# Attention, NF4 feed-forward, selective scan and routed LoRA feed-forward, chained

A Trainium2 kernel in raw Bass, and a series of changes to it. Each change is traced through the code, then its result is given.

Five engine programs run one two-layer block on activations `X` that stay in one SBUF arena, and explicit semaphores order their steps. The attention stage walks `NG = 16` groups: the tensor engine makes scores and value sums in PSUM, the vector engine takes row maxima, the scalar engine does the exponentials, and small sync-queue DMAs move the split maxima from `MTS` into two extra rows of `QT`. Three more stages follow: a feed-forward with NF4 weights, a convolution and state scan over `UNITS = 256` units, and a low-rank expert feed-forward. PSUM banks are shared by several engines, so semaphores such as `rope_read`, `abs_done` and `mx_done` also decide who may touch a bank. The constant `STOP` selects after which stage the engine programs return and `X` is stored to `out`.

## The inputs

The reference program's inputs, by name, type and shape:

~~~text
L0_attn_x: float32 [2, 512, 512]
L0_attn_wq: float32 [512, 512]
L0_attn_bq: float32 [512]
L0_attn_wk: float32 [512, 128]
L0_attn_bk: float32 [128]
L0_attn_wv: float32 [512, 128]
L0_attn_bv: float32 [128]
L0_ffn_w1: float32 [1376, 512]
L0_ffn_w2: float32 [1376, 512]
L0_ffn_w3: float32 [512, 1376]
L1_attn_W_in: float32 [2048, 512]
L1_attn_conv_w: float32 [1024, 4]
L1_attn_conv_b: float32 [1024]
L1_attn_Wx: float32 [64, 1024]
L1_attn_dt_ln_w: float32 [32]
L1_attn_b_ln_w: float32 [16]
L1_attn_c_ln_w: float32 [16]
L1_attn_Wdt: float32 [1024, 32]
L1_attn_dt_bias: float32 [1024]
L1_attn_A: float32 [1024, 16]
L1_attn_D_param: float32 [1024]
L1_attn_W_out: float32 [512, 1024]
L1_ffn_base_w: float32 [512, 512]
L1_ffn_base_b: float32 [512]
L1_ffn_A: float32 [64, 512]
L1_ffn_B: float32 [16, 512, 64]
L1_ffn_router_w: float32 [16, 512]
~~~

## The kernel

This version passes the check below. Parts that the changes do not touch are left out, as marked.

~~~python
from contextlib import ExitStack
from fractions import Fraction
import numpy as np
import concourse.bass as bass
from concourse import mybir
F32 = mybir.dt.float32
BF16 = mybir.dt.bfloat16
U32 = mybir.dt.uint32
ALU = mybir.AluOpType
ACT = mybir.ActivationFunctionType
AXX = mybir.AxisListType.X
P = 128
NB, S, E = 2, 512, 512
NT = NB * S // P
TS_ = S // P
EC = E // P
BANK = 512
H, KV, HD = 32, 8, 16
REP = H // KV
GC = (REP + 1) * HD
QK = KV * GC
NG = NB * KV
PARTS = 6
KROWS = PARTS * HD
HF = 1376
NH = -(-HF // P)
BLK = 64
DI, NS, RK, KC = 1024, 16, 32, 4
DC = DI // P
SP_ = 80
UNITS = DC * NB * 4 * 4
NE, RR = 16, 64
LC = RR + NE
NF4 = np.array([-1.0, -0.6961928009986877, -0.5250730514526367, -0.39491748809814453, -0.28444138169288635,
                -0.18477343022823334, -0.09105003625154495, 0.0, 0.07958029955625534, 0.16093020141124725,
                0.24611230194568634, 0.33791524171829224, 0.44070982933044434, 0.5626170039176941,
                0.7229568362236023, 1.0], np.float32)
EDGES = (NF4[:-1] + NF4[1:]) * np.float32(0.5)
STEPS = NF4[1:] - NF4[:-1]
def sign_args():
    out = []
    for e in EDGES:
        up = np.nextafter(e, np.float32(np.inf))
        for s in (1.5, 1.25, 1.125, 1.75, 1.0625, 1.875, 1.375, 1.625):
            c = np.float32(-float(e) * s)
            for c in (c, np.nextafter(c, np.float32(-1e9)), np.nextafter(c, np.float32(1e9))):
                z = -Fraction(float(c)) / Fraction(s)
                if Fraction(float(e)) < z < Fraction(float(up)):
                    break
            else:
                continue
            break
        else:
            raise AssertionError("no scale separates the edge")
        out.append((s, float(c)))
    return out
SIGNS = sign_args()
CONSTS = {}
def constants():
    at, parts = 0, []
    def put(name, a):
        nonlocal at
        full = np.zeros((P, a.shape[1]), np.float32)
        full[:a.shape[0]] = a
        CONSTS[name] = (at, a.shape[1])
        parts.append(full)
        at += a.shape[1]
    p = np.arange(P)
    put("ident", np.eye(P, dtype=np.float32))
    put("spread", np.concatenate([((p[:, None] % 32) == (8 * s + p[None, :] // NS)) for s in range(4)], 1).astype(np.float32))
# ... lines 71 to 86 left out
    put("iota", np.tile(np.arange(NE, dtype=np.float32), (P, 1)))
    put("edge_bias", np.tile(np.array([c for _, c in SIGNS], np.float32), (P, 1)))
# ... lines 89 to 93 left out
CONST = constants()
def build(nc, STOP, x, cst, wqkv, bqkv, w1, w2, w3, w_in, conv, wx, lnw, wdt, acol, w_out, base_w, base_b, lora_a, lora_b, out):
    ctx = ExitStack()
    with ctx:
        sem = lambda name: ctx.enter_context(nc.semaphore(name))
        arena = ctx.enter_context(nc.sbuf_tensor("arena", [P, 53200], F32))
        psum = ctx.enter_context(nc.psum_tensor("psum", [P, 8 * BANK], F32))
        def at(off, n, rows=P):
            return arena[0:rows, off:off + n]
        def at16(off, n, rows=P):
            return arena[0:rows, off:off + n // 2].bitcast(BF16)
        def bank(b, n=1, rows=P):
            return psum[0:rows, b * BANK:(b + n) * BANK]
        X = at(0, NT * E).rearrange("p (i e) -> p i e", e=E)
        XNT = at(4096, EC * NB * S).rearrange("p (c t) -> p c t", c=EC)
        NCST = CONST.shape[1]
        C = at(8192, NCST)
# ... lines 111 to 114 left out
        MV = at(small + 48, 16).rearrange("p (i s) -> p i s", s=2)
        VARE = at(small + 64, 8)
        RSTD = at(small + 72, 8)
        identb = at16(small + 80, P)
        XN = at(small + 144, 2 * E).rearrange("p (k e) -> p k e", e=E)
# ... lines 120 to 122 left out
        WQ = at(o, EC * 768).rearrange("p (c n) -> p c n", c=EC); o += EC * 768
        BQ = at(o, 768, 1); o += 768
        R = at(o, NT * QK).rearrange("p (i n) -> p i n", i=NT); o += NT * QK
        V1 = at(o, NT * KV * 32).rearrange("p (i k d) -> p i k d", i=NT, k=KV); o += NT * KV * 32
        QC = at(o, QK).rearrange("p (h d) -> p h d", d=HD); o += QK
        QS = at(o, QK).rearrange("p (h d) -> p h d", d=HD); o += QK
        SKW = TS_ * 5 * KROWS
        SK = at16(o, 2 * SKW).rearrange("p (k t s q d) -> p k t s q d", k=2, t=TS_, s=5, d=HD)
        SKF = at16(o, 2 * SKW).rearrange("p (k t s c) -> p k t s c", k=2, t=TS_, s=5); o += SKW
        RES = at(o, TS_ * GC).rearrange("p (t s d) -> p t s d", t=TS_, d=HD); o += TS_ * GC
        LO = at16(o, TS_ * GC).rearrange("p (t s d) -> p t s d", t=TS_, d=HD); o += TS_ * GC // 2
        QT = at16(o, 4 * 5 * S).rearrange("p (k s t) -> p k s t", k=4, s=5); o += 4 * 5 * S // 2
        PR = at(o, 3 * REP * S).rearrange("p (k j t) -> p k j t", k=3, j=REP); o += 3 * REP * S
        OS = at(o, 2 * S).rearrange("p (k t) -> p k t", k=2); o += 2 * S
        MX = at(o, 32).rearrange("p (k t j) -> p k t j", k=2, t=TS_); o += 32
        MS = at16(o, 64).rearrange("p (k t m j) -> p k t m j", k=2, t=TS_, m=2)
        MSF = at16(o, 64).rearrange("p (k t c) -> p k t c", k=2, t=TS_); o += 32
        MTS = at16(o, 2 * S).rearrange("p (k t) -> p k t", k=2); o += S
        REC = at(o, 16).rearrange("p (t j) -> p t j", j=REP); o += 16
        TMP = at(o, TS_ * REP * HD).rearrange("p (t j d) -> p t j d", t=TS_, j=REP); o += TS_ * REP * HD
        assert o <= 41000, o
        o = R0
        HT = at(o, NH * NB * S).rearrange("p (h t) -> p h t", h=NH); o += NH * NB * S
        DQ3 = at(o, NH * E).rearrange("p (h e) -> p h e", h=NH); o += NH * E
        DQT = at(o, 2 * 2 * E).rearrange("p (k w c h) -> p k w c h", k=2, w=2, c=EC); o += 2 * 2 * E
        SG = at(o, NB * S); o += NB * S
# ... lines 149 to 152 left out
        AM = at(o, 4 * 16).rearrange("p (q n) -> p q n", q=4); o += 64
        AM3 = at(o, 4 * 86).rearrange("p (q n) -> p q n", q=4); o += 4 * 86
        NV = at(o, 2 * E); o += 2 * E
        NTB = at(o, 2 * 2 * E).rearrange("p (k n) -> p k n", k=2); o += 4 * E
        NACC = at(o, 2 * E); o += 2 * E
        DQ = at(o, 2 * 2 * E).rearrange("p (k w e) -> p k w e", k=2, w=2); o += 4 * E
# ... lines 159 to 161 left out
        WR = at(46504, 2 * 2 * E).rearrange("p (k w e) -> p k w e", k=2, w=2)
        WI = at(41000, EC * 2 * DI).rearrange("p (c n) -> p c n", c=EC)
        U = at(R0, DC * NB * S).rearrange("p (c t) -> p c t", c=DC)
        GS = at(R0 + 8192, DC * NB * S).rearrange("p (c t) -> p c t", c=DC)
        DU = at(R0 + 16384, DC * NB * S).rearrange("p (c t) -> p c t", c=DC)
        D = at(R0 + 24576, DC * NB * S).rearrange("p (c t) -> p c t", c=DC)
        CV = at(49192, 2 * NB * S).rearrange("p (k t) -> p k t", k=2)
        WX = at(51240, DC * SP_).rearrange("p (c n) -> p c n", c=DC)
        AC = at(51880, P)
        CP = at(52008, DC * 7).rearrange("p (c n) -> p c n", n=7)
        LW = at(52064, 1, SP_)
        WD = at(52065, DI, RK)
        o = R0 + 32768
        SS = at(o, NB * S, SP_)
        SQ = at(o + 1024, NB * S, SP_)
        RMS = at(o + 2048, NB * S, SP_)
        PN = at(o + 3072, NB * S, SP_)
        MXB = at(o + 1024, 2 * NB * S).rearrange("p (k t) -> p k t", k=2)
        BR = at(49192, NB * S)
        CR = at(50216, NB * S)
        GN, AN = 6, 3
        G = at(o, GN * S).rearrange("p (k t) -> p k t", k=GN)
        DA = at(o + GN * S, AN * S).rearrange("p (k t) -> p k t", k=AN)
        DB = at(o + (GN + AN) * S, 2 * S).rearrange("p (k t) -> p k t", k=2)
        HS = [at(51240, S), at(52065, S), at(52577, S)]
        YT = XN[:, 0, :]
        WO = at(4096, DC * E).rearrange("p (c n) -> p c n", c=DC)
        o = R0 + 16384
        BF = at(o, NE * RR * E // P).rearrange("p (c n) -> p c n", c=NE * RR // P); o += NE * RR * E // P
        BW = at(o, EC * E).rearrange("p (c n) -> p c n", c=EC); o += EC * E
        LA = at(o, EC * LC).rearrange("p (c n) -> p c n", c=EC); o += EC * LC
        BB = at(o, E, 1); o += E
        LG = at(o, NT * LC).rearrange("p (i n) -> p i n", i=NT); o += NT * LC
        PB = at(o, NT * NE).rearrange("p (i n) -> p i n", i=NT); o += NT * NE
# ... lines 196 to 199 left out
        IF = at(o, NT * 2).rearrange("p (i n) -> p i n", i=NT); o += NT * 2
        W12 = at(o, NT * 2).rearrange("p (i n) -> p i n", i=NT); o += NT * 2
        R8 = at(o, 4 * NT).rearrange("p (q i) -> p q i", q=4); o += 4 * NT
        Z = at(o, 2 * NE * RR).rearrange("p (k e r) -> p k e r", k=2, e=NE)
        ZF = at(o, 2 * NE * RR).rearrange("p (k c n) -> p k c n", k=2, c=8); o += 2 * NE * RR
        ZT = at(o, 2 * NE * RR).rearrange("p (k c n) -> p k c n", k=2, c=8); o += 2 * NE * RR
# ... lines 206 to 211 left out
        ln_var, ln_rstd, ln_xn, ln_tr, ln_ev = (sem(n) for n in ("ln_var", "ln_rstd", "ln_xn", "ln_tr", "ln_ev"))
        qkv_done, rope_read, rope_done, v_done = (sem(n) for n in ("qkv_done", "rope_read", "rope_done", "v_done"))
        sk_ready, sk_tr, qt_ev = (sem(n) for n in ("sk_ready", "sk_tr", "qt_ev"))
        max_ps, max_read, ms_ready, mt_tr, mt_ev, ld_rows = (
            sem(n) for n in ("max_ps", "max_read", "ms_ready", "mt_tr", "mt_ev", "ld_rows"))
        st_ps, exp_done, pv_done, os_ev, et_tr, et_used, x_attn = (
            sem(n) for n in ("st_ps", "exp_done", "pv_done", "os_ev", "et_tr", "et_used", "x_attn"))
# ... lines 219 to 222 left out
        u_ps, conv_done, u_done, g_ps, gs_done, ssm_ps, ss_ev, sq_done, ms_ps, rr_done, pn_done = (
            sem(n) for n in ("u_ps", "conv_done", "u_done", "g_ps", "gs_done", "ssm_ps", "ss_ev", "sq_done",
                             "ms_ps", "rr_done", "pn_done"))
        dt_ps, sp_done, mx_done, d_done, du_done, bc_ps, bc_ev = (
            sem(n) for n in ("dt_ps", "sp_done", "mx_done", "d_done", "du_done", "bc_ps", "bc_ev"))
        drep, durep, da_done, dbu_done, scan_done, g_done, ysum, y_read, y_done = (
            sem(n) for n in ("drep", "durep", "da_done", "dbu_done", "scan_done", "g_done", "ysum", "y_read", "y_done"))
        abs_done = sem("abs_done")
        wo_ps, x_scan = sem("wo_ps"), sem("x_scan")
        lg_ps, lg_ev, lg_sub, lg_exp, route_done, z_done, z_tr, z_ev, out_ps, out_done, st_out = (
# ... lines 233 to 235 left out
        ROWS_LD = 2 * REP * 16
        class Steps:
            def __init__(self, eng, s):
                self.eng, self.s, self.n = eng, s, 0
            def step(self, ins):
                self.n += 1
                ins.then_inc(self.s, 1)
                return self.n
            def wait(self, n=None):
                self.eng.wait_ge(self.s, self.n if n is None else n)
        block = ctx.enter_context(nc.Block())
        V, A, G_, T = nc.vector, nc.scalar, nc.gpsimd, nc.tensor
# ... lines 248 to 252 left out
        def _(sp):
# ... lines 254 to 258 left out
            sp.dma_start(X[:, TS_:NT, :], xv[:, TS_:NT, :]).then_inc(ld_x[1], 16)
            if STOP >= 2:
                sp.dma_start(W3F.rearrange("p (j n) -> p j n", j=2),
                             w3.rearrange("(j p r) h -> p j (r h)", p=P, r=2)).then_inc(ld_w3, 16)
            def load_w12(h):
                n = ht_rows(h)
                sp.dma_start(WR[0:n, h % 2, 0, :], w1[h * P:h * P + n, :]).then_inc(ld_w12[h % 2], 16)
                sp.dma_start(WR[0:n, h % 2, 1, :], w2[h * P:h * P + n, :]).then_inc(ld_w12[h % 2], 16)
            if STOP >= 2:
                load_w12(0)
                load_w12(1)
            if STOP >= 3:
                sp.dma_start(WX, wx.rearrange("(c p) n -> p c n", p=P)).then_inc(ld_scan, 16)
                sp.dma_start(AC, acol).then_inc(ld_scan, 16)
                sp.dma_start(CP, conv.rearrange("(c p) n -> p c n", p=P)).then_inc(ld_scan, 16)
                sp.dma_start(LW, lnw).then_inc(ld_scan, 16)
                sp.dma_start(WD, wdt).then_inc(ld_scan, 16)
            for g in range(NG):
                sp.wait_ge(mt_ev, g + 1)
                for m in range(2):
                    for j in range(REP):
                        sp.dma_start(QT[KROWS + m:KROWS + m + 1, g % 4, j, :],
                                     MTS[REP * m + j:REP * m + j + 1, g % 2, :]).then_inc(ld_rows, 16)
            if STOP >= 2:
                for h in range(2, NH):
                    sp.wait_ge(nf_v, h - 1)
                    load_w12(h)
            if STOP >= 3:
                sp.wait_ge(nf_v, NH)
                sp.wait_ge(w3_tr, NH)
                sp.dma_start(WI, w_in.rearrange("(c p) n -> p c n", p=P)).then_inc(ld_wi, 16)
                sp.wait_ge(g_ps, DC)
                sp.dma_start(WO, w_out.rearrange("(c p) n -> p c n", p=P)).then_inc(ld_wo, 16)
            if STOP >= 4:
                sp.wait_ge(ysum, UNITS)
                sp.wait_ge(dbu_done, UNITS)
# ... lines 295 to 298 left out
            ov = out.rearrange("(i p) e -> p i e", p=P)
            if STOP >= 4:
                for i in range(NT):
                    sp.wait_ge(out_done, i + 1)
                    sp.dma_start(ov[:, i, :], X[:, i, :]).then_inc(st_out, 16)
                sp.wait_ge(st_out, 16 * NT)
            else:
                s_, n_ = {1: (x_attn, NG), 2: (x_ffn, NT), 3: (x_scan, NT)}[STOP]
                sp.wait_ge(s_, n_)
                sp.dma_start(ov, X).then_inc(st_out, 16)
                sp.wait_ge(st_out, 16)
        @block.vector
        def _(dve):
# ... lines 312 to 341 left out
            def rope(i):
                base = (i % 2) * 2 * BANK
                dve.wait_ge(qkv_done, i + 1)
                ps = psum[:, base:base + QK].rearrange("p (h d) -> p h d", d=HD)
                t = i % TS_
# ... lines 347 to 350 left out
                own.step(V.tensor_tensor(QC, ps, cos, ALU.mult))
                V.tensor_tensor(QS, ps, sin, ALU.mult).then_inc(rope_read, 1)
                dve.wait_ge(rope_read, i + 1)
                r = R[:, i, :].rearrange("p (h d) -> p h d", d=HD)
                V.tensor_tensor(r[:, :, 0:HD // 2], QC[:, :, 0:HD // 2], QS[:, :, HD // 2:HD], ALU.subtract)
# ... lines 356 to 359 left out
            def row_max(g, t):
                if t == 0 and g >= 2:
                    dve.wait_ge(ms_ready, g - 1)
                for j in range(REP):
                    n = (g * TS_ + t) * REP + j
                    dve.wait_ge(max_ps, n + 1)
                    V.tensor_reduce(MX[:, g % 2, t, j:j + 1], bank(n % 2), AXX, ALU.max, negate=True)\
                     .then_inc(max_read, 1)
            def evac_stack(g, r):
                n = 3 * g + r
                dve.wait_ge(sk_tr, n + 1)
                w = 2 if r < 2 else 1
                V.tensor_copy(QT[0:KROWS, g % 4, 2 * r:2 * r + w, :],
                              bank(7)[0:KROWS].bitcast(BF16)[:, 0:w * S].rearrange("p (s t) -> p s t", s=w))\
                 .then_inc(qt_ev, 1)
# ... lines 375 to 388 left out
            for n in range(-3, NG + 1):
                for t in range(TS_):
# ... lines 391 to 394 left out
                    if 0 <= n - 1 and t == 3:
                        finish(n - 1)
            if STOP < 2:
                return
            dve.wait_ge(et_tr, NG)
# ... lines 400 to 410 left out
            def nf4(h):
# ... lines 412 to 430 left out
                def edge(i):
                    return own.step(V.tensor_scalar(NTB[0:n, i % 2, :], v, float(EDGES[i]), float(STEPS[i]),
                                                    ALU.is_gt, ALU.mult))
                edge(0)
                last = edge(1)
                own.wait(last)
                added = own.step(V.scalar_tensor_tensor(acc, NTB[0:n, 0, :], float(NF4[0]), NTB[0:n, 1, :],
                                                        ALU.add, ALU.add))
                own.wait(added)
# ... lines 440 to 454 left out
            def w3_finish(c):
                a, n = w3_cols(c)
                dve.wait_ge(w3_add, (len(EDGES) - 1) * (c + 1))
                k0 = float(np.float32(float(NF4[0]) + float(STEPS.astype(np.float64).sum()) / 2))
                b3 = lambda q: q.rearrange("p (b k) -> p b k", k=BLK)
                V.scalar_tensor_tensor(b3(W3F[:, a:a + n]), b3(W3A[:, c % 2, 0:n]), k0,
                                       AM3[:, 0, a // BLK:(a + n) // BLK].unsqueeze(2).broadcast_to([P, n // BLK, BLK]),
                                       ALU.add, ALU.mult).then_inc(w3_dq, 1)
            def hidden(h):
                n = ht_rows(h)
                dve.wait_ge(silu_done, h + 1)
                V.tensor_tensor(HT[0:n, h, :], SG[0:n], bank(4, 2)[0:n], ALU.mult).then_inc(ht_done, 1)
# ... lines 467 to 472 left out
            for i in range(NT):
                dve.wait_ge(y_ps, i + 1)
                V.tensor_tensor(X[:, i, :], X[:, i, :], bank(i % 2), ALU.add).then_inc(x_ffn, 1)
            if STOP < 3:
                return
            layernorm(2)
            dve.wait_ge(ld_scan, 16 * 5)
            for c in range(DC):
                dve.wait_ge(u_ps, c + 1)
                if c >= 2:
                    dve.wait_ge(u_done, c - 1)
                ps = bank(0, 2).rearrange("p (b t) -> p b t", b=NB)
                cv = CV[:, c % 2, :].rearrange("p (b t) -> p b t", b=NB)
                own.step(V.tensor_scalar(cv, ps, CP[:, c, KC - 1:KC], CP[:, c, KC:KC + 1], ALU.mult, ALU.add))
                for lag in range(1, KC):
                    own.wait()
                    ins = V.scalar_tensor_tensor(cv[:, :, lag:S], ps[:, :, 0:S - lag], CP[:, c, KC - 1 - lag:KC - lag],
                                                 cv[:, :, lag:S], ALU.mult, ALU.add)
                    if lag < KC - 1:
                        own.step(ins)
                    else:
                        ins.then_inc(conv_done, 1)
            dve.wait_ge(rr_done, 1)
            dve.wait_ge(ss_ev, 1)
            V.scalar_tensor_tensor(PN, SS, LW[:, 0:1], RMS, ALU.mult, ALU.mult).then_inc(pn_done, 1)
            dve.wait_ge(pn_done, 1)
            for c in range(DC):
                dve.wait_ge(abs_done, c + 1)
                if c >= 2:
                    dve.wait_ge(d_done, c - 1)
                V.tensor_scalar(MXB[:, c % 2, :], bank(2 * (c % 2), 2), CP[:, c, 5:6], 0.0, ALU.add, ALU.max)\
                 .then_inc(mx_done, 1)
                dve.wait_ge(mx_done, c + 1)
                dve.wait_ge(sp_done, c + 1)
                V.tensor_tensor(D[:, c, :], MXB[:, c % 2, :], CV[:, c % 2, :], ALU.add).then_inc(d_done, 1)
                dve.wait_ge(d_done, c + 1)
                V.tensor_tensor(DU[:, c, :], D[:, c, :], U[:, c, :], ALU.mult).then_inc(du_done, 1)
            dve.wait_ge(bc_ev, 2)
            def times_b(m):
                b = m // 16 % NB
                dve.wait_ge(durep, m + 1)
                if m >= 2:
                    dve.wait_ge(scan_done, m - 1)
                V.tensor_tensor(DB[:, m % 2, :], bank(4 + m % 3), BR[:, b * S:b * S + S], ALU.mult).then_inc(dbu_done, 1)
            def scan(m):
                dve.wait_ge(dbu_done, m + 1)
                dve.wait_ge(da_done, m + 1)
                if m >= 3:
                    dve.wait_ge(g_done, m - 2)
                V.tensor_tensor_scan(HS[m % 3], DA[:, m % AN, :], DB[:, m % 2, :], 0.0, ALU.mult, ALU.add)\
                 .then_inc(scan_done, 1)
            def gate(k):
                c, b = k // NB, k % NB
                dve.wait_ge(ysum, 16 * (k + 1))
                if k:
                    dve.wait_ge(y_done, k)
                V.scalar_tensor_tensor(YT, U[:, c, b * S:b * S + S], CP[:, c, 6:7], bank(7), ALU.mult, ALU.add)\
                 .then_inc(y_read, 1)
                dve.wait_ge(y_read, k + 1)
                g = GS[:, c, b * S:b * S + S]
                V.tensor_tensor(g, g, YT, ALU.mult).then_inc(y_done, 1)
# ... lines 534 to 541 left out
            for i in range(NT):
                dve.wait_ge(wo_ps, i + 1)
                V.tensor_tensor(X[:, i, :], X[:, i, :], bank(i % 2), ALU.add).then_inc(x_scan, 1)
            if STOP < 4:
                return
            layernorm(3)
# ... lines 548 to 585 left out
            def low_rank(i):
                if i >= 2:
                    dve.wait_ge(z_tr, i - 1)
                V.tensor_tensor(Z[:, i % 2], PB[:, i, :].unsqueeze(2).broadcast_to([P, NE, RR]),
                                LG[:, i, 0:RR].unsqueeze(1).broadcast_to([P, NE, RR]), ALU.mult).then_inc(z_done, 1)
# ... lines 591 to 597 left out
        def _(pool):
            own = Steps(pool, pool_step)
            def rstd(k):
                for half in range(2):
                    pool.wait_ge(ln_var, 2 * k + half + 1)
                    G_.tensor_tensor(RSTD[:, TS_ * half:TS_ * half + TS_], VARE[:, TS_ * half:TS_ * half + TS_],
                                     const("mhalf"), ALU.pow).then_inc(ln_rstd, 1)
# ... lines 605 to 631 left out
            def split_max(g):
                pool.wait_ge(max_read, TS_ * REP * (g + 1))
                if g >= 2:
                    pool.wait_ge(mt_tr, g - 1)
                own.step(G_.tensor_copy(MS[:, g % 2, :, 0, :], MX[:, g % 2]))
                own.wait()
                G_.tensor_tensor(MS[:, g % 2, :, 1, :], MX[:, g % 2], MS[:, g % 2, :, 0, :], ALU.subtract)\
                  .then_inc(ms_ready, 1)
            for n in range(-4, NG):
                if n + 4 < NG:
                    stack(n + 4)
                if 0 <= n + 2 < NG:
                    split_max(n + 2)
            if STOP < 2:
                return
            rstd(1)
            pool.wait_ge(am3_done, 1)
            for c in range(W3C):
# ... lines 650 to 657 left out
                for i in range(1, len(EDGES)):
# ... lines 659 to 662 left out
                    G_.tensor_tensor(acc, acc, W3T[:, i % 2, 0:n], ALU.add).then_inc(w3_add, 1)
            if STOP < 3:
                return
            rstd(2)
            for m in range(UNITS):
                b = m // 16 % NB
                pool.wait_ge(bc_ev, 2)
                pool.wait_ge(scan_done, m + 1)
                if m >= GN:
                    pool.wait_ge(ysum, m - GN + 1)
                G_.tensor_tensor(G[:, m % GN, :], HS[m % 3], CR[:, b * S:b * S + S], ALU.mult).then_inc(g_done, 1)
            if STOP < 4:
                return
            rstd(3)
        @block.scalar
        def _(act):
            own = Steps(act, act_step)
            def evac_ln(k):
                for i in range(NT):
                    act.wait_ge(ln_tr, NT * k + i + 1)
                    A.activation(XNT[:, :, i * P:i * P + P], bank(6 + i % 2).rearrange("p (c t) -> p c t", c=EC), ACT.Copy)\
                     .then_inc(ln_ev, 1)
            evac_ln(0)
            act.wait_ge(init_done, 4)
            for i in range(NT):
                act.wait_ge(rope_read, i + 1)
                base = (i % 2) * 2 * BANK + QK
                A.activation(V1[:, i, :, 0:HD], psum[:, base:base + KV * HD].rearrange("p (k d) -> p k d", d=HD), ACT.Copy)\
                 .then_inc(v_done, 1)
            def exps(step):
                if step >= 3:
                    act.wait_ge(pv_done, step - 2)
                for q in range(2):
                    n = 2 * step + q
                    act.wait_ge(st_ps, n + 1)
                    A.activation(PR[:, step % 3, 2 * q:2 * q + 2, :],
                                 bank(2 + 2 * q, 2).rearrange("p (j t) -> p j t", j=2), ACT.Exp, scale=HD ** -0.5)\
                     .then_inc(exp_done, 1)
            for n in range(-1, NG + 1):
                for t in range(TS_):
                    if 0 <= n < NG:
                        exps(TS_ * n + t)
                    if t == 0:
                        if 0 <= n + 1 < NG:
                            act.wait_ge(mt_tr, n + 2)
                            if n + 1 >= 2:
                                act.wait_ge(ld_rows, ROWS_LD * n)
                            A.activation(MTS[0:2 * REP, (n + 1) % 2, :], bank(7)[0:2 * REP].bitcast(BF16)[:, 0:S], ACT.Copy)\
                             .then_inc(mt_ev, 1)
                        if n >= 1:
                            act.wait_ge(pv_done, TS_ * n)
                            if n >= 3:
                                act.wait_ge(et_tr, n - 2)
                            A.activation(OS[:, (n - 1) % 2, :], bank(6), ACT.Copy).then_inc(os_ev, 1)
            if STOP < 2:
                return
            evac_ln(1)
            def w3_chunk(c):
                a, n = w3_cols(c)
                act.wait_ge(w3_v, c + 1)
                ne = len(EDGES)
                def sign(i):
                    if ne * c + i >= 2:
                        act.wait_ge(w3_t, ne * c + i - 1)
                    return own.step(A.activation(W3M[:, i % 2, 0:n], W3V[:, 0:n], ACT.Sign, scale=float(SIGNS[i][0]),
                                                 bias=const("edge_bias")[:, i:i + 1]))
                nxt = sign(0)
                for i in range(ne):
                    made = nxt
# ... lines 732 to 738 left out
                    else:
                        dst = W3T[:, i % 2, 0:n]
                        k = (ne - 1) * c + i
                        if k - 2 >= 1:
                            act.wait_ge(w3_add, k - 2)
                    A.activation(dst, W3M[:, i % 2, 0:n], ACT.Copy, scale=float(STEPS[i]) / 2).then_inc(w3_t, 1)
            for h in range(NH):
                n = ht_rows(h)
# ... lines 747 to 757 left out
            for h in range(NH):
                n = ht_rows(h)
                act.wait_ge(w3_tr, h + 1)
                A.activation(DQ3[0:n, h, :].rearrange("p (j q r) -> p j r q", j=2, r=2),
                             bank(6 + h % 2)[0:n].rearrange("p (j r q) -> p j r q", j=2, r=2), ACT.Copy).then_inc(w3_ev, 1)
            if STOP < 3:
                return
            evac_ln(2)
            for c in range(DC):
                act.wait_ge(conv_done, c + 1)
                A.activation(U[:, c, :], CV[:, c % 2, :], ACT.Silu).then_inc(u_done, 1)
                act.wait_ge(g_ps, c + 1)
                A.activation(GS[:, c, :], bank(2, 2), ACT.Silu).then_inc(gs_done, 1)
            act.wait_ge(ssm_ps, 1)
            A.activation(SQ, bank(4, 2)[0:SP_], ACT.Square).then_inc(sq_done, 1)
            A.activation(SS, bank(4, 2)[0:SP_], ACT.Copy).then_inc(ss_ev, 1)
            act.wait_ge(ms_ps, 1)
            own.step(A.activation(RMS, bank(6, 2)[0:SP_], ACT.Ln, bias=const("eps", SP_)))
            own.wait()
            A.activation(RMS, RMS, ACT.Exp, scale=-0.5).then_inc(rr_done, 1)
            for c in range(DC):
                act.wait_ge(dt_ps, c + 1)
                if c >= 2:
                    act.wait_ge(d_done, c - 1)
                A.activation(CV[:, c % 2, :], bank(2 * (c % 2), 2), ACT.Abs, bias=CP[:, c, 5:6]).then_inc(abs_done, 1)
                act.wait_ge(abs_done, c + 1)
                own.step(A.activation(CV[:, c % 2, :], CV[:, c % 2, :], ACT.Exp, scale=-1.0))
                own.wait()
                A.activation(CV[:, c % 2, :], CV[:, c % 2, :], ACT.Ln, bias=const("one")).then_inc(sp_done, 1)
            act.wait_ge(d_done, DC)
            for k, dst in enumerate((BR, CR)):
                act.wait_ge(bc_ps, k + 1)
                A.activation(dst, bank(4 + 2 * k, 2), ACT.Copy).then_inc(bc_ev, 1)
            for m in range(UNITS):
                chunk, i, s = m // 32, m % 4, m // 4 % 4
                act.wait_ge(drep, m + 1)
                if m >= AN:
                    act.wait_ge(scan_done, m - AN + 1)
                A.activation(DA[:, m % AN, :], bank(i), ACT.Exp, scale=AC[:, chunk * 16 + 4 * i + s:chunk * 16 + 4 * i + s + 1])\
                 .then_inc(da_done, 1)
            if STOP < 4:
                return
            evac_ln(3)
            for i in range(NT):
                act.wait_ge(lg_ps, i + 1)
                A.activation(LG[:, i, :], bank(4 + i % 2)[:, 0:LC], ACT.Copy).then_inc(lg_ev, 1)
            act.wait_ge(lg_sub, 1)
            A.activation(PB, PB, ACT.Exp).then_inc(lg_exp, 1)
# ... lines 806 to 812 left out
        def _(pe):
            def transpose_ln(k):
                for i in range(NT):
                    pe.wait_ge(ln_xn, NT * k + i + 1)
                    if i >= 2:
                        pe.wait_ge(ln_ev, NT * k + i - 1)
                    for c in range(EC):
                        mm = T.transpose(bank(6 + i % 2)[:, c * P:c * P + P], XN[:, i % 2, c * P:c * P + P], ident)
                    mm.then_inc(ln_tr, 1)
# ... lines 822 to 824 left out
            for i in range(NT):
                pe.wait_ge(ln_ev, i + 1)
                if i >= 2:
                    pe.wait_ge(rope_read, i - 1)
                    pe.wait_ge(v_done, i - 1)
                for a, n in ((0, BANK), (BANK, 768 - BANK)):
                    o_ = psum[:, (i % 2) * 2 * BANK + a:(i % 2) * 2 * BANK + a + n]
                    T.matmul(o_, const("ones_row", 1), BQ[:, a:a + n], start=True, stop=False)
                    for c in range(EC):
                        mm = T.matmul(o_, XNT[:, c, i * P:i * P + P], WQ[:, c, a:a + n], start=False, stop=(c == EC - 1))
                mm.then_inc(qkv_done, 1)
            used = {"mt": 0, "qt": 0, "et": 0}
            def bank7_free():
                for s_, n_ in ((mt_ev, used["mt"]), (qt_ev, used["qt"]), (et_used, used["et"])):
                    if n_:
                        pe.wait_ge(s_, n_)
            def turn_stack(g, r):
                pe.wait_ge(sk_ready, g + 1)
                bank7_free()
                used["qt"] += 1
                dst = bank(7)[0:KROWS].bitcast(BF16)
                for s in range(2 * r, min(2 * r + 2, 5)):
                    for t in range(TS_):
                        c = ((s - 2 * r) * TS_ + t) * P
                        mm = T.transpose(dst[:, c:c + P], SKF[:, g % 2, t, s, :], identb)
                mm.then_inc(sk_tr, 1)
            def score_rows(g, t):
                pe.wait_ge(qt_ev, 3 * (g + 1))
                for j in range(REP):
                    n = (g * TS_ + t) * REP + j
                    if n >= 2:
                        pe.wait_ge(max_read, n - 1)
                    T.matmul(bank(n % 2), QT[0:KROWS, g % 4, j, t * P:t * P + P], QT[0:KROWS, g % 4, REP, :],
                             start=True, stop=True).then_inc(max_ps, 1)
            def turn_max(g):
                pe.wait_ge(ms_ready, g + 1)
                bank7_free()
                used["mt"] += 1
                for t in range(TS_):
                    mm = T.transpose(bank(7)[0:2 * REP].bitcast(BF16)[:, t * P:t * P + P], MSF[:, g % 2, t, :], identb)
                mm.then_inc(mt_tr, 1)
            def score_cols(g, t):
                pe.wait_ge(ld_rows, ROWS_LD * (g + 1))
                for q in range(2):
                    n = 2 * (g * TS_ + t) + q
                    if n >= 2:
                        pe.wait_ge(exp_done, n - 1)
                    for j in range(2 * q, 2 * q + 2):
                        mm = T.matmul(bank(2 + j), QT[0:KROWS + 2, g % 4, REP, t * P:t * P + P],
                                      QT[0:KROWS + 2, g % 4, j, :], start=True, stop=True)
                    mm.then_inc(st_ps, 1)
            def values(step):
                g, t = step // TS_, step % TS_
                pe.wait_ge(exp_done, 2 * step + 2)
                if t == 0 and g:
                    pe.wait_ge(os_ev, g)
                for j in range(REP):
                    mm = T.matmul(bank(6)[32 * j:32 * j + 32], V1[:, TS_ * (g // KV) + t, g % KV, :],
                                  PR[:, step % 3, j, :], start=(t == 0), stop=(t == TS_ - 1))
                mm.then_inc(pv_done, 1)
            def turn_out(g):
                pe.wait_ge(os_ev, g + 1)
                bank7_free()
                used["et"] += 1
                for t in range(TS_):
                    mm = T.transpose(bank(7)[:, t * P:t * P + P], OS[:, g % 2, t * P:t * P + P], ident)
                mm.then_inc(et_tr, 1)
            pe.wait_ge(init_done, 4)
            pe.wait_ge(rope_read, NT)
            pe.wait_ge(v_done, NT)
            for n in range(-3, NG + 1):
                for t in range(TS_):
# ... lines 897 to 906 left out
                    if t == 3 and n >= 1:
                        turn_out(n - 1)
            if STOP < 2:
                return
            bank7_free()
# ... lines 912 to 945 left out
            for i in range(NT):
# ... lines 947 to 951 left out
                mm.then_inc(y_ps, 1)
            if STOP < 3:
                return
            transpose_ln(2)
# ... lines 956 to 959 left out
            def to_ssm(c):
                pe.wait_ge(u_done, c + 1)
                for b in range(NB):
                    mm = T.matmul(bank(4 + b)[0:SP_], WX[:, c, :], U[:, c, b * S:b * S + S], start=(c == 0), stop=(c == DC - 1))
                if c == DC - 1:
                    mm.then_inc(ssm_ps, 1)
# ... lines 966 to 983 left out
            for c in range(DC):
# ... lines 985 to 987 left out
                for b in range(NB):
                    mm = T.matmul(bank(2 * (c % 2) + b), WD[:, c * P:c * P + P], PN[0:RK, b * S:b * S + S], start=True, stop=True)
                mm.then_inc(dt_ps, 1)
            for k, a in enumerate((RK, 64)):
                for b in range(NB):
# ... lines 993 to 997 left out
            def sum_states(Q):
                for i in range(4):
                    m = 4 * Q + i
                    s, k = Q % 4, Q // 4
                    if s == 0 and i == 0 and k:
                        pe.wait_ge(y_read, k)
                    pe.wait_ge(g_done, m + 1)
                    T.matmul(bank(7)[32 * i:32 * i + 32], const("gather")[:, 32 * s:32 * s + 32], G[:, m % GN, :],
                             start=(s == 0), stop=(s == 3)).then_inc(ysum, 1)
# ... lines 1007 to 1025 left out
            for i in range(NT):
# ... lines 1027 to 1030 left out
                mm.then_inc(wo_ps, 1)
            if STOP < 4:
                return
            transpose_ln(3)
# ... lines 1035 to 1043 left out
            pe.wait_ge(lg_ev, NT)
            for i in range(NT + 1):
                if i < NT:
                    pe.wait_ge(z_done, i + 1)
                    if i >= 2:
                        pe.wait_ge(z_ev, i - 1)
                    for c in range(8):
                        mm = T.transpose(bank(2 + 2 * (i % 2), 2)[:, c * P:c * P + P], ZF[:, i % 2, c, :], ident)
                    mm.then_inc(z_tr, 1)
                    if i >= 2:
                        pe.wait_ge(out_done, i - 1)
                    T.matmul(bank(i % 2), const("ones_row", 1), BB, start=True, stop=False)
                    for c in range(EC):
                        T.matmul(bank(i % 2), XNT[:, c, i * P:i * P + P], BW[:, c, :], start=False, stop=False)
                if i:
                    pe.wait_ge(z_ev, i)
                    for c in range(8):
                        mm = T.matmul(bank((i - 1) % 2), ZT[:, (i - 1) % 2, c, :], BF[:, c, :], start=False, stop=(c == 7))
                    mm.then_inc(out_ps, 1)
def kernel(**inputs):
    import concourse.bacc as _bacc
    from concourse.bass_utils import run_bass_kernel_spmd as _run
    STOP = 4
    a = {k: np.asarray(v) for k, v in inputs.items()}
    q = a["L0_attn_wq"].reshape(E, KV, REP * HD)
    k = a["L0_attn_wk"].reshape(E, KV, HD)
    bq, bk = a["L0_attn_bq"].reshape(1, KV, REP * HD), a["L0_attn_bk"].reshape(1, KV, HD)
    wqkv = np.concatenate([np.concatenate([q, k], 2).reshape(E, QK), a["L0_attn_wv"]], 1)
    bqkv = np.concatenate([np.concatenate([bq, bk], 2).reshape(1, QK), a["L0_attn_bv"].reshape(1, KV * HD)], 1)
    conv = np.concatenate([a["L1_attn_conv_w"], a["L1_attn_conv_b"][:, None], a["L1_attn_dt_bias"][:, None],
                           a["L1_attn_D_param"][:, None]], 1)
    wx = a["L1_attn_Wx"].T
    wxp = np.zeros((DI, SP_), np.float32)
    wxp[:, 0:RK + NS] = wx[:, 0:RK + NS]
    wxp[:, 64:SP_] = wx[:, RK + NS:]
    lnw = np.zeros((SP_, 1), np.float32)
    lnw[0:RK, 0] = a["L1_attn_dt_ln_w"]
    lnw[RK:RK + NS, 0] = a["L1_attn_b_ln_w"]
    lnw[64:SP_, 0] = a["L1_attn_c_ln_w"]
    arrays = {
        "x": a["L0_attn_x"].reshape(NB * S, E), "cst": CONST, "wqkv": wqkv, "bqkv": bqkv,
        "w1": a["L0_ffn_w1"], "w2": a["L0_ffn_w2"], "w3": a["L0_ffn_w3"],
        "w_in": a["L1_attn_W_in"].T, "conv": conv, "wx": wxp, "lnw": lnw, "wdt": a["L1_attn_Wdt"].T,
        "acol": a["L1_attn_A"].reshape(DI * NS // P, P).T, "w_out": a["L1_attn_W_out"].T,
        "base_w": a["L1_ffn_base_w"].T, "base_b": a["L1_ffn_base_b"].reshape(1, E),
        "lora_a": np.concatenate([a["L1_ffn_A"].T, a["L1_ffn_router_w"].T], 1),
        "lora_b": a["L1_ffn_B"].transpose(0, 2, 1).reshape(NE * RR, E),
    }
    arrays = {n: np.ascontiguousarray(v) for n, v in arrays.items()}
    nc = _bacc.Bacc("TRN2", target_bir_lowering=False, num_devices=1)
    args = [nc.dram_tensor(n, v.shape, F32, kind="ExternalInput").ap() for n, v in arrays.items()]
    out = nc.dram_tensor("out", (NB * S, E), F32, kind="ExternalOutput").ap()
    build(nc, STOP, *args, out)
    r = _run(nc, [arrays], core_ids=[0])
    return r.results[0]["out"].reshape(NB, S, E)
~~~

## The check

Each version is built for the chip and then run in the instruction-level simulator with its race detector on. The run must end, and the outputs must be finite and agree with the reference within bounds. A version can fail by a data race (a PSUM bank conflict among them), a semaphore race, a deadlock, NaN or inf, wrong values, a read of memory that it has not written, or a refusal by the build. The simulator fills memory that was never written with NaN and refuses most reads of bytes that still belong to an earlier tile.

## Change 1, to the kernel above

~~~diff
--- before.py
+++ after.py
@@ -497,7 +497,7 @@
             V.scalar_tensor_tensor(PN, SS, LW[:, 0:1], RMS, ALU.mult, ALU.mult).then_inc(pn_done, 1)
             dve.wait_ge(pn_done, 1)
             for c in range(DC):
-                dve.wait_ge(abs_done, c + 1)
+                dve.wait_ge(dt_ps, c + 1)
                 if c >= 2:
                     dve.wait_ge(d_done, c - 1)
                 V.tensor_scalar(MXB[:, c % 2, :], bank(2 * (c % 2), 2), CP[:, c, 5:6], 0.0, ALU.add, ALU.max)\
~~~

The change makes the vector engine wait on `dt_ps` instead of `abs_done` before it computes `MXB` from the PSUM banks. Two things are to be checked: whether the scalar engine's `Abs` and the vector engine's `MXB` instruction are kept from accessing the same bank at the same time, and whether the next `WD` matmul into those banks comes after both reads have finished.

The `WD` matmul for c fills `bank(2 * (c % 2) + b)`, banks 0 and 1 at c = 0, and raises `dt_ps` to 1. The scalar engine's `Abs` waits for `dt_ps` at `c + 1` and reads `bank(2 * (c % 2), 2)`. With the new line the vector engine's `MXB` instruction waits for the same count and reads the same two banks. Both cover 128 partitions and 1024 columns. At c = 0 the `if c >= 2:` waits do not apply on either side, and `mx_done` and `sp_done` are raised only after these reads.

One increment therefore releases both reads together, and each starts in bank 0. The Trainium skill's page "PSUM — Partial Sum Buffer" states that two engines reading one bank in the same 32-partition quadrant collide, with corrupted reads. This is a race on bank 0 in the first trip.

For the refill, `mx_done` used to imply a finished `Abs`, because `MXB` came after `abs_done`. It now reports the vector engine's read alone. The collision at c = 0 comes before any refill of banks 0 and 1.

Verdict: it fails with a data race.

Result: the version failed with a data race.

~~~text
PsumBankConflict: PSUM bank conflict (core 0): Activation READ(psum) and the earlier DVE READ(psum) both use PSUM bank 0, partitions 0-31, and nothing orders them: the earlier instruction is DVE instruction #919 and engine Activation is only synchronized with DVE instructions through #918. Two engines may not access one 2048-byte PSUM bank within the same 32-partition quadrant at the same time, reads included and whether or not their bytes overlap (here partitions 0-127 on DVE and 0-127 on Activation): the bank is one single-ported RAM per partition and the hardware does not arbitrate. On trn2 the NEFF runs to completion and NRT reports TRAINIUM_NC_ERROR_TYPE_PSUM_COLLISION (NRT_EXEC_COMPLETED_WITH_ERR, code 1004), a colliding read can return corrupted data and a colliding Activation or DVE write is mostly dropped; measured for every pairing of a PE write, an Activation read or write and a DVE read or write in one block, clean across quadrants and across banks. Order the two with a semaphore wait, or put them on different banks. (neuron-cc's scheduler fences such pairs, in a pass concourse does not run; Tile serializes the accesses to each PSUM bank.)
[cut]
~~~

## Change 2, to the kernel above

~~~diff
--- before.py
+++ after.py
@@ -1,5 +1,4 @@
 from contextlib import ExitStack
-from fractions import Fraction
 import numpy as np
 import concourse.bass as bass
 from concourse import mybir
@@ -44,8 +43,7 @@
         for s in (1.5, 1.25, 1.125, 1.75, 1.0625, 1.875, 1.375, 1.625):
             c = np.float32(-float(e) * s)
             for c in (c, np.nextafter(c, np.float32(-1e9)), np.nextafter(c, np.float32(1e9))):
-                z = -Fraction(float(c)) / Fraction(s)
-                if Fraction(float(e)) < z < Fraction(float(up)):
+                if float(e) * s < -float(c) < float(up) * s:
                     break
             else:
                 continue
@@ -706,7 +704,7 @@
                         if 0 <= n + 1 < NG:
                             act.wait_ge(mt_tr, n + 2)
                             if n + 1 >= 2:
-                                act.wait_ge(ld_rows, ROWS_LD * n)
+                                act.wait_ge(ld_rows, 32 * n)
                             A.activation(MTS[0:2 * REP, (n + 1) % 2, :], bank(7)[0:2 * REP].bitcast(BF16)[:, 0:S], ACT.Copy)\
                              .then_inc(mt_ev, 1)
                         if n >= 1:
~~~

The change replaces the `Fraction` test in `sign_args` with a float comparison and lowers the scalar engine's `ld_rows` threshold before writing `MTS` from `ROWS_LD * n` to `32 * n`. Two things are to be checked: whether the row DMAs have finished reading an `MTS` slot before it is overwritten, and whether every pair in `SIGNS` still separates its edge from the next float32.

`MTS` has two slots, and the write for group n + 1 reuses the slot that group n - 1's eight DMAs read. `ROWS_LD` is 2 × 4 × 16 = 128, so 32 * n counts far fewer increments than those groups make. In front of this write, though, the scalar program runs `exps(TS_ * n + t)` with t = 0, which waits for `st_ps` at 8n + 2.

Groups 0 to n - 1 give only 8n increments of `st_ps`, so the next one comes from a `score_cols` that waited for `ld_rows` at 128 * (n + 1) or more. Group n + 1's DMAs wait for `mt_ev` at n + 2, which only this write raises, so 128 * (n + 1) is the most `ld_rows` can hold. Reaching it means that groups 0 to n have landed in full. The slot is free, and the smaller wait is already met.

In `sign_args` an edge has at most 24 significant bits and each `s`, such as 17/16 or 15/8, at most 5. Their product fits float64 exactly. As `s` is positive, `float(e) * s < -float(c) < float(up) * s` decides exactly as the `Fraction` test did, and `SIGNS` is unchanged.

Verdict: it passes the check.

Result: the version passed the check.

## Change 3, to the kernel above

~~~diff
--- before.py
+++ after.py
@@ -864,7 +864,7 @@
                     mm = T.transpose(bank(7)[0:2 * REP].bitcast(BF16)[:, t * P:t * P + P], MSF[:, g % 2, t, :], identb)
                 mm.then_inc(mt_tr, 1)
             def score_cols(g, t):
-                pe.wait_ge(ld_rows, ROWS_LD * (g + 1))
+                pe.wait_ge(ld_rows, 32 * (g + 1))
                 for q in range(2):
                     n = 2 * (g * TS_ + t) + q
                     if n >= 2:
@@ -1063,7 +1063,7 @@
 def kernel(**inputs):
     import concourse.bacc as _bacc
     from concourse.bass_utils import run_bass_kernel_spmd as _run
-    STOP = 4
+    STOP = 1
     a = {k: np.asarray(v) for k, v in inputs.items()}
     q = a["L0_attn_wq"].reshape(E, KV, REP * HD)
     k = a["L0_attn_wk"].reshape(E, KV, HD)
~~~

The change lowers the `ld_rows` threshold in `score_cols` from `ROWS_LD * (g + 1)` to `32 * (g + 1)` and sets `STOP` to 1. Two things are to be checked: whether all row DMAs of group `g` have landed in `QT` before `score_cols` reads those rows, and whether the `X` stored after the attention stage is the result that the reference holds.

For each group sync issues 2 × `REP` = 8 DMAs, and each adds 16 to `ld_rows`, 128 per group. They run m = 0 with j = 0 to 3, then m = 1. At g = 0 `score_cols` now waits for 32 and then reads `QT[0:KROWS + 2, g % 4, j, :]` for j = 0 and 1, which needs the first, second, fifth and sixth DMA. All eight are in flight on one semaphore.

The Trainium skill's page "DMA: Bandwidth & Descriptors" says that a DMA's engines finish independently and that an intermediate count does not tell which bytes have landed. A count of 32 can come from the first two DMAs, from the last two, or from parts of several, so the wait at g = 0 does not fix which increments meet it. Even two complete DMAs leave some of the needed rows unwritten. At g = 1 the wait is 64, which group 0's 128 already covers. This is a race on `ld_rows`.

`STOP = 1` is a second fault: `X` is stored after `x_attn`, without the feed-forward, scan and last stage. It shows only when outputs are compared, and the first `score_cols` comes long before that.

Verdict: it fails with a semaphore race.

Result: the version failed with a semaphore race.

~~~text
SemaphoreRace: PE (I-2217) waits for semaphore $129 ld_rows >= 32, which can be met by SP (I-58) (incremented it to 16), SP (I-59) (incremented it to 32) and also by SP (I-64) (incremented it to 112), SP (I-65) (incremented it to 128): on hardware the wait may pass after either.
~~~
